# A change to a kernel

A Trainium2 kernel in raw Bass. Each change is traced through the code before it is run; then its result is given, and at the end why.

## The inputs

From the reference program:

~~~python
kernel_name = 'mk_seq_postln_d1_jaxref_r8_310f0e'
~~~

The reference program's inputs, by name, type and shape:

~~~text
L0_attn_x: float32 [16, 512, 128]
L0_attn_Wq: float32 [128, 128]
L0_attn_Wk: float32 [128, 128]
L0_attn_Wv: float32 [128, 128]
L0_attn_Wo: float32 [128, 128]
L0_attn_G1: float32 [128, 8]
L0_attn_G2: float32 [8, 128]
L0_attn_gamma: float32 [128]
L0_attn_beta: float32 [128]
L0_attn_theta: float32 [16, 1, 8]
L0_ffn_router_w: float32 [8, 128]
L0_ffn_rg: float32 [8, 128, 512]
L0_ffn_ru: float32 [8, 128, 512]
L0_ffn_rd: float32 [8, 512, 128]
L0_ffn_sg: float32 [128, 1024]
L0_ffn_su: float32 [128, 1024]
L0_ffn_sd: float32 [1024, 128]
~~~

## The kernel

This version passes the check below. Parts that the changes do not touch are left out, as marked.

~~~python
import concourse.bass as bass
from concourse import mybir
from contextlib import ExitStack
f32 = mybir.dt.float32
f32r = mybir.dt.float32r
bf16 = mybir.dt.bfloat16
i32 = mybir.dt.int32
u32 = mybir.dt.uint32
ALU = mybir.AluOpType
ACT = mybir.ActivationFunctionType
AX = mybir.AxisListType
P = 128
D = 128
B, S = 16, 512
# ... lines 15 to 27 left out
DIRECT = 10
# ... lines 29 to 36 left out
def build(nc, x, wqk, wvg, g1t, g2, wo, gamma, beta, theta, rwt, rg, ru, rd, sg, su, sd, out):
# ... lines 38 to 40 left out
    with ctx:
# ... lines 42 to 51 left out
        before = sb("before", [P, P], bf16)
# ... lines 53 to 167 left out
        once_ld = (sem("queries_doubled"), sem("keys_doubled"))
# ... lines 169 to 185 left out
        a_xhi = sem("xhi_ready"); a_silu = sem("silu_ready"); a_v = sem("v_ready"); a_th = sem("gate_ready")
        a_kt = sem("kt_ready"); a_out = sem("out_copied"); a_x1T = sem("x1T_ready"); a_tw = sem("route_tanh")
        v_xlo = sem("xlo_ready"); v_qk = sem("qk_turned"); v_mask = sem("energies_masked"); v_S = sem("state_masked")
        v_y = sem("gated"); v_bn = sem("stats"); v_ag = sem("moments"); v_lm = sem("means_negated"); v_ve = sem("variance_eps"); v_ln = sem("ln_steps")
        v_x1 = sem("x1_ready"); v_lg = sem("logits_copied"); v_rt = sem("route_steps"); v_M = sem("choices_ready")
        v_gap = sem("gap_ready"); v_slot = sem("slots_ready"); v_pos = sem("positions_read")
        v_e0 = sem("first_expert_noted"); v_tok = sem("tokens_noted")
        v_M2 = sem("mean_square_steps"); v_P = sem("slot_steps")
        g_c1 = sem("shift1"); g_c2 = sem("shift2"); a_nm = sem("gated_normed"); g_xb = sem("x_beta"); g_r1 = sem("rstd1"); g_r2 = sem("rstd2")
        g_fill = sem("dispatch_table_filled"); g_sc = (sem("rows_dispatched_even"), sem("rows_dispatched_odd"))
        g_q0 = (sem("first_q_by_head_first"), sem("first_q_by_head_second")); g_qm = (sem("q_by_head_first"), sem("q_by_head_second"))
        sp_x1 = sem("sums_stored"); xs_free = sem("sums_kept")
        e_ld = sem("expert_weights_loaded"); e_ldx = sem("expert_rows_loaded"); e_xT = sem("e_transposed"); e_gt = sem("e_gate"); e_gu = sem("e_up"); e_dn = sem("e_down")
        e_hi = sem("e_xhi"); e_lo = sem("e_xlo"); e_silu = sem("e_silu"); e_h = sem("e_hidden"); e_y = sem("e_copied")
        e_w = sem("e_weights_split"); s_ld = sem("shared_loaded"); sd_ld = sem("shared_down_loaded_again"); s_w = sem("shared_split")
        e_ix = sem("e_goal_steps"); e_goal = sem("e_goals")
        e_sc = (sem("e_scattered_even"), sem("e_scattered_odd"))
        m_ld = [sem(f"m_loaded{i}") for i in range(NB)]; m_st = [sem(f"m_stored{i}") for i in range(NB)]
        m_x1 = (sem("x1_loaded_even"), sem("x1_loaded_odd")); m_x1T = sem("m_x1_transposed"); m_a = sem("m_x1T_ready"); m_half = sem("m_last_half_down"); m_sum = sem("m_last_sum"); m_o2 = sem("m_last_rows")
        pe_again = sem("rows_turned_again")
        m_s = sem("m_shift"); sp_x1b = sem("x1_stored")
        m_bn = sem("m_stats"); m_ag = sem("m_moments"); m_ve = sem("m_variance_eps"); m_r = sem("m_rstd"); m_o = sem("m_normed")
        def need(eng, s, value):
            if value > 0:
                eng.wait_ge(s, value)
        def last(n):
            return min(n, B - 1)
        def within(b, lo, hi):
            return lo <= b <= hi
        def stage1(eng, step, blocks=range(-1, B)):
            for b in blocks:
                step(b, b % 2)
        def shared_turn(b):
            if 2 <= b < DIRECT + 2:
                return b - 2
            return None
        def spare_turn(b, k):
            return 2 * (b - DIRECT - 2) + k
        def dispatches(n):
            return P * (n // 2) if n > 1 else 0
        def loads_of_q(b):
            return P * b + P // 2 if b >= 0 else 0
        def q_by_head(eng, par, g2, h, loaded):
            rows = slice(16 * h, 16 * h + 16)
            eng.dma_start(QM[rows, g2, h % 2].rearrange("p t c n -> p (t c n)"),
                          QT[rows, par, g2].rearrange("p t n -> p (t n)")).then_inc(loaded, 16)
        products = KT[:, 0].rearrange("p i (a b) -> p i a b", b=FINE)
        coarse = [sines[:, i, 0:2 * COARSE].rearrange("p (t a) -> p t a", t=2).unsqueeze(3).broadcast_to([P, 2, COARSE, FINE])
                  for i in (0, 1)]
        fine = [sines[:, i, 2 * COARSE:PARTS].rearrange("p (t b) -> p t b", t=2).unsqueeze(2).broadcast_to([P, 2, COARSE, FINE])
                for i in (0, 1)]
        def down_T(q):
            return sf[:, (8 * q + 7) % SF]
        def gates_before(b, c):
            q = shared_turn(b)
            if q is not None:
                return 8 * q + (0, 1, 3, 6)[c]
            if not no_ffn(b):
                return 0
            return 8 * SPARE + spare_turn(b, 0) + ((0, 0, 1, 2) if b == DIRECT + 2 else (1, 2, 2, 2) if b == B - 1 else (1, 1, 2, 2))[c]
        def masks_before_spare(b, k):
            if b == DIRECT + 2:
                return 8 * b + (3, 5)[k]
            return 8 * b + ((-1, 1) if b == B - 1 else (-1, 3))[k]
        def normed_by_act(b):
            return shared_turn(b) is not None
        def normed_before(b):
            return min(max(b - 2, 0), DIRECT)
# ... lines 254 to 260 stand in the diff
            return (UB if n == 1 else PB[0])[:]
        def position_bank(b):
            if no_ffn(b):
                return (UB[:] if b < B - 1 else PB[1])[:, 0:8 * NC]
            return SBK[:, P:P + 8 * NC]
        def stage2(eng, step):
            for e in range(E):
                step(e, e % 2)
        def stage3(eng, group):
            for g in range(LATE + 1):
                group(g)
        def late(i):
            return (B - 4, B - 3, B - 1)[i]
        SPARE, RELOADED, AGAIN = DIRECT, DIRECT + 1, DIRECT + 2
        def rows_stored(b):
            return sum(16 if k < DIRECT + 4 else 32 for k in range(DIRECT + 2, b + 1) if k != B)
        EARLY_SUMS = [m for m in range(B) if m not in [late(i) for i in range(LATE)]]
        JOBS = [[(m, False) for m in EARLY_SUMS[0:3]]]
        for g in range(1, LATE):
            JOBS.append([(late(g - 1), True)] + [(m, False) for m in EARLY_SUMS[5 * g - 2:5 * g + 3]])
        JOBS.append([(late(LATE - 1), True)])
        FIRST_JOB = [sum(len(x) for x in JOBS[:g]) for g in range(LATE + 1)]
        ALL_JOBS = [j for x in JOBS for j in x]
        block = ctx.enter_context(nc.Block())
        @block.sync
        def _(sp):
            theta_v = theta.rearrange("(h t d) i -> t h d i", t=2, d=HD)
            sp.dma_start(theta_s[0::2], theta_v[0]).then_inc(ld_t, 16)
            sp.dma_start(theta_s[1::2], theta_v[1]).then_inc(ld_t, 16)
            sp.dma_start(xin[:, 0], x_v[0]).then_inc(ld_x, 16)
            sp.dma_start(sq[:, 0], wqk).then_inc(ld_q, 16)
            for dst, src in [(g1t_s, g1t), (g2_s, g2), (wvg_s[:, 0:D], wvg)]:
                sp.dma_start(dst, src).then_inc(ld_g, 16)
            for dst, src in [(bet[:], beta.rearrange("(o d) -> o d", o=1).broadcast_to([P, D])), (wo_s[:], wo), (rwt_s[:], rwt),
                             (gam[:], gamma.rearrange("(o d) -> o d", o=1).broadcast_to([P, D]))]:
                sp.dma_start(dst, src).then_inc(ld_w, 16)
            sp.wait_ge(ld_x, 16)
            sp.dma_start(xin[:, 1], x_v[1]).then_inc(ld_x, 16)
            sp.dma_start(sraw[0], sg).then_inc(s_ld, 16)
            sp.dma_start(sraw[1], su).then_inc(s_ld, 16)
            sp.dma_start(sraw[2].rearrange("p (f d) -> p f d", d=D), sd.rearrange("(f p) d -> p f d", p=P)).then_inc(s_ld, 16)
            sp.wait_ge(c_pool, 1)
            sp.sem_inc(xs_free, 2)
            def load_weights(e, par):
                sp.dma_start(wraw[:, par, 0], rg[e]).then_inc(e_ld, 16)
                sp.dma_start(wraw[:, par, 1], ru[e]).then_inc(e_ld, 16)
                sp.dma_start(wd[:, par], rd[e].rearrange("(f p) d -> p f d", p=P)).then_inc(e_ld, 16)
            def load_rows(e, par):
                sp.dma_start(xg[:, par], xg_r[e]).then_inc(e_ldx, 16)
            xg_r = xg_d.rearrange("(e p j) d -> e p j d", e=E, p=P)
            def step(b, par):
                if within(b, 0, 13):
                    need(sp, ld_x, 16 * (b + 2))
                    need(sp, pe_xT, b + 1)
                    need(sp, g_xb, b + 1)
                    sp.dma_start(xin[:, par], x_v[b + 2]).then_inc(ld_x, 16)
                if no_ffn(b) or b == B + 1:
                    need(sp, v_x1, 4 * (b - 1))
                    sp.dma_start(sum_b[b - 2].rearrange("p (c d) -> p c d", c=NC), x1[:, par, :, 0:D]).then_inc(sp_x1b, 16)
                    if b < DIRECT + 4:
                        sp.wait_ge(sp_x1b, rows_stored(b))
                        sp.dma_start(x1t[:, par].rearrange("p c d -> p (c d)"), sum_b[b - 2]).then_inc(m_x1[par], 16)
                    else:
                        n = [late(i) for i in range(LATE)].index(b - 2)
                        sp.dma_start(x1_d[n].rearrange("p (c d) -> p c d", c=NC), x1[:, par, :, 0:D]).then_inc(sp_x1b, 16)
                        sp.wait_ge(sp_x1b, rows_stored(b))
                def double(f, fp, i):
                    need(sp, a_silu, 4 * f + 2 * i + 2)
# ... lines 329 to 333 left out
                    for g2 in (0, 1):
                        rows = sq[P // 2 * g2:P // 2 * (g2 + 1), i]
                        for t2 in (0, 1):
                            if i == 0:
                                sp.dma_start(QT[t2::2, fp, :, g2], rows.rearrange("p (t n) -> p t n", t=2)).then_inc(once_ld[0], 16)
                            else:
                                sp.dma_start(KT[t2::2, fp, g2], rows).then_inc(once_ld[1], 16)
# ... lines 341 to 345 left out
                if projected_once(b + 1):
                    double(b + 1, 1 - par, 0)
                if shared_turn(b - 1) is not None:
                    keep_sum(shared_turn(b - 1), shared_turn(b - 1))
                if projected_once(b + 1):
                    double(b + 1, 1 - par, 1)
                if within(b, -1, 14):
# ... lines 353 to 359 left out
                if b == B:
# ... lines 361 to 363 left out
                    keep_sum(SPARE, DIRECT)
                if b == B + 1:
                    keep_sum(RELOADED, DIRECT + 1)
# ... lines 367 to 373 left out
            def step(e, par):
                if within(e, 0, E - 2):
# ... lines 376 to 379 left out
                if within(e, 0, E - 3):
# ... lines 381 to 414 left out
        def _(gp):
# ... lines 416 to 477 left out
            def step(b, par):
# ... lines 479 to 523 left out
                if 3 <= b < DIRECT + 2:
                    q = shared_turn(b)
# ... lines 526 to 542 left out
                elif b == DIRECT + 2:
# ... lines 544 to 556 left out
                elif DIRECT + 2 < b < B - 1:
# ... lines 558 to 591 left out
                if within(b, 1, B):
                    need(gp, v_ve, 2 * b)
                    g.tensor_tensor(rr[:, 1 - par], vq[:], minus_half[:].rearrange("p (a c) -> p a c", a=2),
                                    ALU.pow).then_inc(g_r2, 1)
                    if normed_by_act(b):
                        need(gp, g_r2, b)
                        g.tensor_tensor(centred2[:], less_mean2[:], rr[:, 1 - par, 0], ALU.mult).then_inc(g_c2, 1)
                if within(b, -1, 14) and not DIRECT + 1 < b < B - 2:
                    input_and_bias(f)
                if b == 0:
                    gp.wait_ge(s_ld, 48)
                    for i in (0, 1):
                        split_shared(i)
                if b >= B - 1:
                    dispatch(b, range(b == B - 1, 2 * NC))
            stage1(gp, step, range(-1, B + 2))
            gp.wait_ge(pe_vg, 2 * B)
            gp.wait_ge(pe_dn, SPARE + 1)
            def split(k, kp):
                for i in (0, 1):
                    need(gp, e_ld, 48 * (k + 1))
                    g.tensor_copy(we_hi[:, kp, i], wraw[:, kp, i]).then_inc(e_w, 1)
                    need(gp, e_w, 4 * k + 2 * i + 1)
                    g.tensor_tensor(we_lo[:, kp, i], wraw[:, kp, i], we_hi[:, kp, i].bitcast(f32),
                                    ALU.subtract).then_inc(e_w, 1)
            split(0, 0)
            gp.wait_ge(sp_x1, 16 * EARLY)
            gp.wait_ge(sp_x1b, rows_stored(B + 1))
            def step(e, par):
                if within(e, 0, E - 2):
                    split(e + 1, 1 - par)
                need(gp, e_goal, e + 1)
                need(gp, e_sc[1 - par], 8 * CT * (e + par))
                for n, (t0, cnt) in enumerate(GROUPS):
                    need(gp, e_y, 3 * e + n + 1)
                    for t in range(t0, t0 + cnt):
                        g.indirect_dma_start(out=sum_d, out_offset=bass.IndirectOffsetOnAxis(ap=goal_i[:, par, t:t + 1], axis=0),
                                             in_=ye[:, par, t, :], in_offset=None, bounds_check=NT - 1,
                                             oob_is_err=False, compute_op=ALU.add).then_inc(e_sc[par], 16)
            stage2(gp, step)
            def group(g):
                for n in range(FIRST_JOB[g], FIRST_JOB[g] + len(JOBS[g])):
                    i = n % NB
                    need(gp, m_ve, 2 * (n + 1))
                    need(gp, m_o, 4 * (n - NB + 1))
                    nc.gpsimd.tensor_tensor(rs3[:, i], ve[:], minus_half[:, 0:NC], ALU.pow).then_inc(m_r, 1)
                    need(gp, m_r, n + 1)
                    nc.gpsimd.tensor_tensor(shift[:, i], minus_mean[:, i], rs3[:, i], ALU.mult).then_inc(m_s, 1)
            stage3(gp, group)
        @block.scalar
        def _(act):
            a = nc.scalar
            act.wait_ge(c_pool, 1)
            a.activation(warm[:], zeros[:, 0:1], ACT.Silu).then_inc(c_warm, 1)
            def clear(t, count):
                return a.activation(t.rearrange("p (a n) -> p a n", n=P), zeros[:].unsqueeze(1).broadcast_to([P, count // P, P]), ACT.Copy)
            clear(VP[:, 0].rearrange("p c n -> p (c n)"), 4 * 512).then_inc(z_vp, 1)
            act.wait_ge(ld_q, 16)
            hi_by_copy, raw_by_copy = by_copy(wqk_hi), sq[:, 0].rearrange("p (h t d) -> p h t d", t=2, d=HD)
            a.activation(hi_by_copy, raw_by_copy, ACT.Copy).then_inc(a_wq, 1)
            def silu(f, par, i):
                if projected_once(f):
                    need(act, pe_qk, 4 * f + 2 * i + 2)
                    need(act, v_qk, 4 * f)
                    need(act, once_ld[i], 64 * (f - 3))
                    a.activation(sq[:, i], PB[i][:], ACT.Silu).then_inc(a_silu, 2)
# ... lines 658 to 665 stand in the diff
            def copy_out(b, c, par):
                need(act, pe_av, 4 * b + c + 1)
                need(act, pe_wo, b - 1)
                a.activation(oT[:, par, P * c:P * (c + 1)].rearrange("p (s n) -> p s n", s=2), AV2[:, :, T * c:T * (c + 1)],
                             ACT.Copy).then_inc(a_out, 1)
            def values(f, par, i):
                need(act, pe_vg, 2 * f + i + 1)
                need(act, pe_av, 4 * (f - 1))
                for c in (0, 1):
                    src = PB[i][:, 256 * c:256 * c + D].rearrange("p (j i d) -> p j i d", j=4, i=4)
                    a.activation(vp_view(par, 2 * i + c), src, ACT.Copy).then_inc(a_v, 1)
                need(act, v_y, f - 1)
                src = PB[i][:].rearrange("p (c n) -> p c n", c=2)[:, :, D:2 * D]
                dst = th[:, par].rearrange("p (c n) -> p c n", c=NC)[:, 2 * i:2 * i + 2]
                a.activation(dst, src, ACT.Tanh, scale=0.5).then_inc(a_th, 1)
            def shared_silu(b, f, q=None):
                q = shared_turn(b) if q is None else q
                if q is not None:
                    n = 8 * q + f
                    need(act, pe_gt, n + 1)
                    need(act, v_hl, n - SF + 1)
                    a.activation(sf[:, n % SF], GB[:], ACT.Silu).then_inc(a_sf, 1)
            def hidden_hi(b, f, q=None):
                q = shared_turn(b) if q is None else q
                if q is not None:
                    n = 8 * q + f
                    need(act, v_h, n + 1)
                    if f == 0:
                        need(act, pe_dn, q)
                    a.activation(hs_hi[:, f], sf[:, n % SF], ACT.Copy).then_inc(a_hh, 1)
            def copy_down(q):
                need(act, pe_dn, q + 1)
                need(act, pe_dT, q)
                a.activation(down_T(q), UB[:], ACT.Copy).then_inc(a_dT, 1)
            def normed(b):
                need(act, g_c1, normed_before(b + 1))
                need(act, v_ln, 8 * (b - 1))
                for c in range(NC):
                    a.activation(wv[:, c], y2[:, c], ACT.Identity, scale=rs[:, c:c + 1], bias=centred1[:, c:c + 1]).then_inc(a_nm, 1)
            def scaled(b, buf):
                need(act, g_c2, normed_before(b + 1))
                need(act, g_sc[(b - 1) % 2], dispatches(b - 1))
                need(act, sp_x1b, rows_stored(b - 1))
                for c in range(NC):
                    a.activation(x1[:, buf, c, 0:D], s1[:, c], ACT.Identity, scale=rr[:, buf, 0, c:c + 1],
                                 bias=centred2[:, c:c + 1]).then_inc(v_x1, 1)
            def step(b, par):
                f, fp = b + 1, 1 - par
                front, core = within(b, -1, 14), within(b, 0, B - 1)
                def input_hi(n=f):
                    need(act, pe_xT, n + 1)
                    need(act, pe_vg, 2 * n)
                    a.activation(xhi[:, 0], input_bank(n), ACT.Copy).then_inc(a_xhi, 1)
                def rows_turned():
                    need(act, pe_x1T, b - 1)
                    a.activation(x1T[:], PB[1][:], ACT.Copy).then_inc(a_x1T, 1)
                def rows_hi():
                    need(act, a_x1T, b - 1)
                    a.activation(xhi[:, 1], x1T[:], ACT.Copy).then_inc(a_x1h, 1)
                def keys_by_token():
                    for i in (0, 1):
                        need(act, pe_kt, 2 * f + i + 1)
                        need(act, pe_S, NS * (f - 1))
                        a.activation(Kt[:, fp, 2 * i:2 * i + 2], PB[i][:].rearrange("p (c n) -> p c n", c=2),
                                     ACT.Copy).then_inc(a_kt, 1)
                def opening():
# ... lines 732 to 740 left out
                    for i in range(4):
                        silu(f, fp, i)
# ... lines 743 to 747 left out
                def first_blocks():
# ... lines 749 to 754 left out
                    silu(f, fp, 0)
                    if b == 0:
                        silu(f, fp, 1)
                    copy_out(b, 0, par)
                    if b > 0:
                        silu(f, fp, 1)
                    silu(f, fp, 2)
                    copy_out(b, 1, par)
                    silu(f, fp, 3)
                    if b == 0:
                        act.wait_ge(c_pool, 25)
                        a.activation(before[:], before_f, ACT.Copy).then_inc(a_bf, 1)
                        act.wait_ge(z_vp, 2)
                    values(f, fp, 0)
                    values(f, fp, 1)
                    copy_out(b, 2, par)
                    keys_by_token()
                def with_feed_forward():
                    if b == 2:
                        input_hi()
                    copy_out(b - 1, 3, 1 - par)
                    if b > 2:
                        scaled(b - 1, par)
                        input_hi()
                        rows_turned()
                        rows_hi()
                        if shared_turn(b - 1) is not None:
                            copy_down(shared_turn(b - 1))
                        silu(f, fp, 0)
                    else:
                        silu(f, fp, 0)
                        rows_turned()
                        rows_hi()
                    copy_out(b, 0, par)
                    shared_silu(b, 0)
                    silu(f, fp, 1)
                    hidden_hi(b, 0)
                    shared_silu(b, 1)
                    second_choice(b, par)
                    hidden_hi(b, 1)
                    copy_out(b, 1, par)
                    shared_silu(b, 2)
                    values(f, fp, 0)
                    hidden_hi(b, 2)
                    shared_silu(b, 3)
                    shared_silu(b, 4)
                    hidden_hi(b, 3)
                    normed(b)
                    hidden_hi(b, 4)
                    copy_out(b, 2, par)
                    shared_silu(b, 5)
                    values(f, fp, 1)
                    hidden_hi(b, 5)
                    keys_by_token()
                    shared_silu(b, 6)
                    shared_silu(b, 7)
                    hidden_hi(b, 6)
                    hidden_hi(b, 7)
                def with_spare_pairs():
                    s0, s1 = spare_turn(b, 0), spare_turn(b, 1)
                    if b == DIRECT + 2:
                        copy_out(b - 1, 3, 1 - par)
                        scaled(b - 1, par)
                        input_hi()
                        copy_down(shared_turn(b - 1))
                    else:
                        input_hi()
                        copy_out(b - 1, 3, 1 - par)
                        shared_silu(b, s0, SPARE)
                    silu(f, fp, 0)
                    if b == DIRECT + 2:
                        rows_turned()
                        rows_hi()
                        copy_out(b, 0, par)
# ... lines 829 to 836 stand in the diff
                        copy_out(b, 2, par)
                    else:
                        hidden_hi(b, s0, SPARE)
                        silu(f, fp, 1)
                        copy_out(b, 0, par)
                        shared_silu(b, s1, SPARE)
# ... lines 843 to 850 stand in the diff
                    if b == DIRECT + 2:
                        shared_silu(b, s1, SPARE)
                    keys_by_token()
                    second_choice(b, par)
                    if b == DIRECT + 2:
                        hidden_hi(b, s1, SPARE)
                def last_block():
                    s0, s1 = spare_turn(b, 0), spare_turn(b, 1)
                    shared_silu(b, s0, SPARE)
                    copy_out(b - 1, 3, 1 - par)
                    hidden_hi(b, s0, SPARE)
                    copy_out(b, 0, par)
                    shared_silu(b, s1, SPARE)
                    rows_turned()
                    copy_out(b, 1, par)
                    hidden_hi(b, s1, SPARE)
                    copy_out(b, 2, par)
                    second_choice(b, par)
                if b == -1:
                    opening()
                elif b < 2:
                    first_blocks()
                elif b < DIRECT + 2:
                    with_feed_forward()
                elif b < B - 1:
                    with_spare_pairs()
                else:
                    last_block()
            def second_choice(b, par):
                need(act, v_gap, b - 1)
                a.activation(x1[:, par, :, D + 2], gapr[:], ACT.Tanh, scale=0.5).then_inc(a_tw, 1)
            def vp_view(par, c):
                v = VP[:, par, c]
                return bass.AP(tensor=v.tensor, offset=v.offset, ap=[list(v.ap[0]), [128, 4], [40, 4], [1, 8]])
            stage1(act, step)
            def spread_silu(r, f):
                n = 8 * r + f
                need(act, pe_gt, n + 1)
                need(act, v_h, n - 1)
                if r == RELOADED and f == 0:
                    need(act, v_hl, 8 * RELOADED)
                a.activation(sf[:, f % 2], (GB[:], EB2[:, 0])[f % 2], ACT.Silu).then_inc(a_sf, 1)
            copy_down(SPARE)
            copy_out(B - 1, 3, 1)
            act.wait_ge(pe_again, 1)
            act.wait_ge(pe_up, 8 * RELOADED)
            a.activation(xhi[:, 1], OB[:], ACT.Copy).then_inc(a_x1h, 1)
            for f in range(3):
                spread_silu(RELOADED, f)
            act.wait_ge(pe_x1T, B - 1)
            a.activation(x1T[:], PB[1][:], ACT.Copy).then_inc(a_x1T, 1)
            for f in range(3, 6):
                spread_silu(RELOADED, f)
            second_choice(B, 0)
            spread_silu(RELOADED, 6)
            spread_silu(RELOADED, 7)
            act.wait_ge(pe_again, 2)
            act.wait_ge(pe_up, 8 * AGAIN)
            a.activation(xhi[:, 1], OB[:], ACT.Copy).then_inc(a_x1h, 1)
            act.wait_ge(pe_x1T, B)
            a.activation(x1T[:], PB[1][:], ACT.Copy).then_inc(a_x1T, 1)
            second_choice(B + 1, 1)
            for f in range(8):
                spread_silu(AGAIN, f)
            def split_late(r, n):
# ... lines 916 to 920 left out
            def step(e, par):
# ... lines 922 to 940 left out
                if within(e, 0, E - 2):
                    split(e + 1, 1 - par, (0, 1))
                group(1)
                if within(e, 0, E - 2):
# ... lines 945 to 950 left out
            def group(g):
# ... lines 952 to 974 left out
                if within(g, 0, LATE - 2):
# ... lines 976 to 980 left out
        def _(dve):
# ... lines 982 to 1017 left out
            def turn(f, fp, i):
                dst = QT[:, fp, :, i] if i < 2 else KT[:, fp, i % 2]
                if projected_once(f):
                    need(dve, once_ld[i // 2], 64 * (f - 2))
# ... lines 1022 to 1024 left out
                need(dve, a_silu, 4 * f + i + 1)
# ... lines 1026 to 1034 left out
            def mask(b, par, c):
                if within(b, 0, B - 1):
# ... lines 1037 to 1042 left out
            def mask_state(b, k):
                if within(b, 0, B - 1) and k < NS:
# ... lines 1045 to 1057 left out
            def shared_hidden(b, f, q=None):
                q = shared_turn(b) if q is None else q
                if q is not None:
# ... lines 1061 to 1064 left out
            def hidden_lo(b, f, q=None):
                q = shared_turn(b) if q is None else q
                if q is not None:
# ... lines 1068 to 1171 left out
            def step(b, par):
                f, fp = b + 1, 1 - par
                front = within(b, -1, 14)
                back, route = within(b, 1, B), within(b, 2, B + 1)
# ... lines 1176 to 1220 left out
                def with_feed_forward():
                    mask_state(b, 0)
                    if shared_turn(b - 1) is not None:
# ... lines 1224 to 1229 left out
                    if shared_turn(b - 1) is None:
# ... lines 1231 to 1233 left out
                    if shared_turn(b - 1) is not None:
# ... lines 1235 to 1237 left out
                    if shared_turn(b - 1) is not None:
# ... lines 1239 to 1271 left out
                def with_spare_pairs():
                    s0, s1 = spare_turn(b, 0), spare_turn(b, 1)
                    mask_state(b, 0)
                    if b == DIRECT + 2:
# ... lines 1276 to 1377 left out
                elif b < DIRECT + 2:
# ... lines 1379 to 1431 left out
            def step(e, par):
# ... lines 1433 to 1477 left out
                if within(e, 0, E - 2):
                    split(e + 1, 1 - par, (0, 1))
                group(1)
                if within(e, 0, E - 2):
# ... lines 1482 to 1489 left out
            def group(g):
# ... lines 1491 to 1553 left out
                for f in range(8):
# ... lines 1555 to 1560 left out
                    if within(g, 1, LATE - 1) and f in (2, 5):
                        stats(n + 1 + f // 5)
                    if within(g, 1, LATE - 1) and f in (3, 6):
                        spread(n + 1 + f // 6)
                if within(g, 0, LATE - 2):
# ... lines 1566 to 1571 left out
        def _(pe):
# ... lines 1573 to 1578 left out
            def project(f, i):
                bank = i % 2
                once = projected_once(f)
                if i == 0:
                    need(pe, a_xhi, f + 1)
                    need(pe, v_xlo, f + 1)
                    if f == 1:
                        need(pe, a_kt, 1)
                elif i == 1:
                    if f - 1 > DIRECT + 2:
                        need(pe, a_kt, 2 * f)
                    elif shared_turn(f - 1) is not None:
                        need(pe, v_lg, f - 2)
                    else:
                        need(pe, a_x1T, f - 2)
                    if f == 0:
                        pe.wait_ge(a_g, 1)
                elif i == 2:
                    need(pe, a_silu, 4 * f + 1)
                    need(pe, v_y, f - 1)
                else:
                    need(pe, a_silu, 4 * f + 2)
                    need(pe, v_lg, f - 2)
                cols = slice(P * i, P * (i + 1))
                if once:
                    cols = slice(2 * P * i, 2 * P * (i + 1), 2)
                    three(PB[bank][:], wqk_hi[:, cols], wqk_lo[:, cols], xhi[:, 0], xlo[:, 0]).then_inc(pe_qk, 2)
                    return
                three(PB[bank][:], wqk_hi[:, cols], wqk_lo[:, cols], xhi[:, 0], xlo[:, 0]).then_inc(pe_qk, 1)
# ... lines 1608 to 1651 left out
            def step(b, par):
                f, fp = b + 1, 1 - par
                front, core = within(b, -1, 14), within(b, 0, B - 1)
                back, route = within(b, 1, B), within(b, 2, B + 1)
# ... lines 1656 to 1675 left out
                def state(c, i):
# ... lines 1677 to 1679 left out
                    if k == 0:
                        need(pe, a_kt, 2 * b + 2)
                        need(pe, a_v, 4 * b + 4)
                        if b <= DIRECT + 2:
# ... lines 1684 to 1693 left out
                def shared_gate(f, q=None):
                    q = shared_turn(b) if q is None else q
# ... lines 1696 to 1707 left out
                def shared_up(f, q=None):
                    q = shared_turn(b) if q is None else q
# ... lines 1710 to 1720 left out
                def states_and_out(c):
# ... lines 1722 to 1727 left out
                    if c == 1 and shared_turn(b - 1) is not None:
                        down_back(shared_turn(b - 1), UB)
# ... lines 1730 to 1744 left out
                def values_projected(i):
                    need(pe, a_silu, 4 * f + 4 if projected_once(f) else 4 * f + 3 + i)
                    if projected_once(f):
# ... lines 1748 to 1764 left out
                def opening():
# ... lines 1766 to 1770 left out
                    for i in range(4):
                        project(f, i)
# ... lines 1773 to 1776 left out
                def first_blocks():
# ... lines 1778 to 1780 left out
                    project(f, 0)
# ... lines 1782 to 1784 left out
                    if b == 0:
                        project(f, 1)
                    states_and_out(1)
                    if b > 0:
                        project(f, 1)
                    energies_and_state(1)
                    project(f, 2)
                    states_and_out(2)
                    project(f, 3)
                    energies_and_state(2)
                    values_projected(0)
                    values_projected(1)
                    states_and_out(3)
                    keys_turned()
                    energies_and_state(3)
                def with_feed_forward():
                    if b == 2:
                        input_turned()
                        states_and_out(0)
                        project(f, 0)
                        energies_and_state(0)
                        turn_x1(b, par)
                        states_and_out(1)
                    else:
                        states_and_out(0)
                        down_by_column(shared_turn(b - 1), range(3))
                        input_turned()
                        turn_x1(b, par)
                        energies_and_state(0)
                        down_by_column(shared_turn(b - 1), range(3, 8))
                        project(f, 0)
                        states_and_out(1)
                    logits(b)
                    shared_gate(0)
                    project(f, 1)
                    shared_up(0)
                    energies_and_state(1)
                    project_out(b)
                    shared_pair(1)
                    states_and_out(2)
                    shared_gate(2)
                    values_projected(0)
                    shared_up(2)
                    energies_and_state(2)
                    shared_pair(3)
                    shared_pair(4)
                    states_and_out(3)
                    shared_gate(5)
                    values_projected(1)
                    shared_up(5)
                    energies_and_state(3)
                    keys_turned()
                    positions(b)
                    shared_pair(6)
                    shared_pair(7)
                def with_spare_pairs():
                    s0, s1 = spare_turn(b, 0), spare_turn(b, 1)
                    if b == DIRECT + 2:
                        states_and_out(0)
                        down_by_column(shared_turn(b - 1), range(3))
                        input_turned()
                        energies_and_state(0)
                        down_by_column(shared_turn(b - 1), range(3, 8))
                    else:
                        input_turned()
                        states_and_out(0)
                        shared_pair(s0, SPARE)
                        energies_and_state(0)
                    project(f, 0)
                    if b == DIRECT + 2:
                        turn_x1(b, par)
                        states_and_out(1)
                        project(f, 1)
                        project_out(b)
                        energies_and_state(1)
# ... lines 1860 to 1867 stand in the diff
                        states_and_out(3)
                        shared_pair(s1, SPARE)
                    else:
                        project(f, 1)
                        states_and_out(1)
                        project_out(b)
                        energies_and_state(1)
                        shared_gate(s1, SPARE)
                        turn_x1(b, par)
# ... lines 1877 to 1885 stand in the diff
                    energies_and_state(3)
                    keys_turned()
                    positions(b)
                def last_block():
                    s0, s1 = spare_turn(b, 0), spare_turn(b, 1)
                    shared_gate(s0, SPARE)
                    states_and_out(0)
                    shared_up(s0, SPARE)
                    energies_and_state(0)
                    project_out(b)
                    states_and_out(1)
                    shared_pair(s1, SPARE)
                    turn_x1(b, par)
                    energies_and_state(1)
                    logits(b)
                    down_by_column(SPARE, (0, 1))
                    states_and_out(2)
                    down_by_column(SPARE, (2, 3))
                    energies_and_state(2)
                    down_by_column(SPARE, (4,))
                    positions(b)
                    states_and_out(3)
                    down_by_column(SPARE, (5,))
                    energies_and_state(3)
                    down_by_column(SPARE, (6, 7))
                if b == -1:
                    opening()
                elif b < 2:
                    first_blocks()
                elif b < DIRECT + 2:
                    with_feed_forward()
                elif b < B - 1:
                    with_spare_pairs()
                elif b == B - 1:
                    last_block()
            def turn_x1(b, par):
                need(pe, v_x1, 4 * (b - 1))
                need(pe, a_kt, 2 * last(b) + 2)
                if DIRECT + 2 < b < B - 1:
                    need(pe, a_silu, 4 * b + 6)
                need(pe, v_lg, b - 2)
                if b == B:
                    need(pe, v_pos, b)
                for c in range(NC):
                    ins = t.transpose(PB[1][:, P * c:P * (c + 1)], x1[:, par, c, 0:D], ident[:])
                ins.then_inc(pe_x1T, 1)
            def project_out(b):
                need(pe, a_out, 4 * b)
                need(pe, a_silu, 4 * last(b + 1) + 1)
                need(pe, v_y, b - 1)
                if b == 1:
                    pe.wait_ge(ld_w, 4 * 16)
                for c in range(NC):
                    ins = t.matmul(PB[0][:, P * c:P * (c + 1)], oT[:, (b - 1) % 2, P * c:P * (c + 1)], wo_s[:],
                                   start=True, stop=True)
                ins.then_inc(pe_wo, 1)
            def logits(b):
                need(pe, a_x1T, b - 1)
                need(pe, a_silu, 4 * last(b + 1) + (0 if shared_turn(b) is not None else 2))
                for c in range(NC):
                    ins = t.matmul(PB[1][:, 8 * c:8 * c + 8], x1T[:, P * c:P * (c + 1)], rwt_s[:], start=True, stop=True)
                ins.then_inc(pe_lg, 1)
            def positions(b):
                need(pe, v_M, 6 * (b - 2) + 3)
                if no_ffn(b):
                    need(pe, v_h, 8 * SPARE + spare_turn(b, 1) + 1)
                    need(pe, v_lg, b - 1)
                else:
                    need(pe, v_S, NS * (last(b) + 1))
                o = position_bank(b)
                t.matmul(o.rearrange("p (c e) -> p c e", c=NC), ones[:], seen[:].unsqueeze(1).broadcast_to([P, NC, 8]),
                         start=True, stop=False)
                mf = mb[:].rearrange("p c e -> p (c e)")
                for k in (1, 2, 3):
                    t.matmul(o[:, 8 * k:8 * NC], ones[:], mf[:, 0:8 * (NC - k)], start=False, stop=False,
                             skip_group_check=True)
                t.matmul(o, before[:], mf, start=False, stop=True).then_inc(pe_pos, 1)
            def three_r(dst, tok):
                t.matmul(dst, xhi[:, 0, tok], wvg_hi, start=True, stop=False)
                t.matmul(dst, xhi[:, 0, tok], wvg_lo, start=False, stop=False)
                return t.matmul(dst, xlo[:, 0, tok], wvg_hi, start=False, stop=True)
            def v_rows(par, c, half, j, tok):
                v = VP[tok, par, c]
                return bass.AP(tensor=v.tensor, offset=v.offset + 256 * half + 128 * j, ap=[list(v.ap[0]), [40, 4], [1, 8]])
            stage1(pe, step)
            def spread_pair(r, f):
                n = 8 * r + f
                ff = slice(P * f, P * (f + 1))
                if f == 0:
                    need(pe, a_x1h, r + 1)
                    need(pe, v_x1l, r + 1)
                if r == RELOADED and f < 2:
                    (need(pe, a_sf, n), need(pe, v_mask, 8 * B))[f]
                need(pe, a_sf, n - 1)
                three((GB[:], EB2[:, 0])[f % 2], ws_hi[:, 0, ff], ws_lo[:, 0, ff], xhi[:, 1], xlo[:, 1]).then_inc(pe_gt, 1)
                need(pe, v_h, n - 1)
                if f == 0:
                    if r == RELOADED:
                        need(pe, a_dT, r)
                    else:
                        need(pe, v_xs, r)
                three((UB[:], EB2[:, 1])[f % 2], ws_hi[:, 1, ff], ws_lo[:, 1, ff], xhi[:, 1], xlo[:, 1]).then_inc(pe_up, 1)
            def spread_down(r, cs):
                need(pe, v_h, 8 * r + 7)
                need(pe, sd_ld, 16)
                for c in cs:
                    for f in range(8):
                        if c == 0 and f == 7:
                            need(pe, v_h, 8 * (r + 1))
                        ins = t.matmul(UB[:, P * c:P * (c + 1)], hs[:, f, P * c:P * (c + 1)], sd_s[:, f],
                                       start=(f == 0), stop=(f == 7))
                if NC - 1 in cs:
                    ins.then_inc(pe_dn, 1)
            def turn_again(k, rows):
                need(pe, a_x1h, RELOADED + k)
                need(pe, v_x1l, RELOADED + k)
                for c in range(NC):
                    ins = t.transpose(OB[:, P * c:P * (c + 1)], rows[:, c, 0:D], ident[:])
                ins.then_inc(pe_again, 1)
            from_states(B - 1, 1, 3)
            attend(B - 1, 1, 3)
            pe.wait_ge(m_x1[1], 16)
            turn_again(0, x1t[:, 1])
            project_out(B)
            for f in range(3):
                spread_pair(RELOADED, f)
            turn_x1(B, 0)
# ... lines 2013 to 2036 left out
            def step(e, par):
# ... lines 2038 to 2075 left out
                if within(e, 0, E - 2):
                    turn_rows(e + 1, 1 - par, (0, 1))
                gate_up(1)
                if within(e, 0, E - 2):
# ... lines 2080 to 2088 left out
            def group(g):
# ... lines 2090 to 2103 left out
                if within(g, 0, LATE - 2):
# ... lines 2105 to 2140 left out
~~~

## The check

Each version is built for the chip and then run in the instruction-level simulator with its race detector on. The run must end, and the outputs must be finite and agree with the reference within bounds. A version can fail by a data race, a semaphore race, a deadlock, NaN or inf, wrong values, a read of memory that it has not written, or a refusal by the build. The simulator fills memory that was never written with NaN and refuses most reads of bytes that still belong to an earlier tile. The race detector takes semaphore waits and drains, with what follows from them, as order. Queue order serves between TensorE's matmuls and transposes, except in the row-tile case below; on another engine it does not order a compute instruction's write after an earlier compute instruction's read, whatever the distance. It also counts as data races, when nothing orders them, two engines on one PSUM bank and 32-partition quadrant, reads included; two matmuls from different row tiles of one tiling mode into one bank and quadrant; and two Pool instructions in which different Q7 cores both read or both write the same 16 partitions, the cores being counted from each operand's start partition. A wait on an engine's compute instruction covers its earlier compute instructions. Most reads of SBUF or PSUM bytes last written under another tensor's name are refused, padding included.

## Change 1, to the kernel above

~~~diff
--- before.py
+++ after.py
@@ -254,7 +254,7 @@
         def by_copy(w):
             return w.rearrange("p (h d t) -> p h t d", t=2, d=HD)
         def projected_once(f):
-            return within(f, 3, DIRECT + 2)
+            return within(f, 3, B - 1)
         def no_ffn(b):
             return DIRECT + 2 <= b < B
         def input_bank(n):
@@ -658,8 +658,6 @@
                     return
                 need(act, pe_qk, 4 * f + i + 1)
                 need(act, v_qk, 4 * f + i - 1)
-                if f == DIRECT + 3:
-                    need(act, once_ld[i % 2], 64 * DIRECT)
                 if f == 0 and i == 0:
                     act.wait_ge(v_wq, 1)
                 a.activation(sq[:, i % 2], PB[i % 2][:], ACT.Silu).then_inc(a_silu, 1)
@@ -829,8 +827,6 @@
                         silu(f, fp, 1)
                         copy_out(b, 1, par)
                         shared_silu(b, s0, SPARE)
-                        silu(f, fp, 2)
-                        silu(f, fp, 3)
                         values(f, fp, 0)
                         hidden_hi(b, s0, SPARE)
                         values(f, fp, 1)
@@ -843,8 +839,6 @@
                         rows_turned()
                         copy_out(b, 1, par)
                         hidden_hi(b, s1, SPARE)
-                        silu(f, fp, 2)
-                        silu(f, fp, 3)
                         values(f, fp, 0)
                         copy_out(b, 2, par)
                         values(f, fp, 1)
@@ -1860,8 +1854,6 @@
                         logits(b)
                         states_and_out(2)
                         shared_pair(s0, SPARE)
-                        project(f, 2)
-                        project(f, 3)
                         energies_and_state(2)
                         values_projected(0)
                         values_projected(1)
@@ -1877,9 +1869,7 @@
                         shared_up(s1, SPARE)
                         states_and_out(2)
                         logits(b)
-                        project(f, 2)
                         energies_and_state(2)
-                        project(f, 3)
                         values_projected(0)
                         states_and_out(3)
                         values_projected(1)
~~~

### Trace

1. The hunks in order:
   - `projected_once` now covers f = 3..15 instead of 3..12, so f = 13, 14, 15 (steps b = 12, 13, 14) change path.
   - `silu` loses its one-off wait on `once_ld` at f = 13.
   - In ScalarE's `with_spare_pairs`, `silu(f, fp, 2)` and `silu(f, fp, 3)` go from both branches.
   - In TensorE's `with_spare_pairs`, `project(f, 2)` and `project(f, 3)` go from both branches.
   - Touched: PB[0], PB[1], sq, QT, KT, `pe_qk`, `a_silu`, `once_ld`, `v_qk`, and every wait counted in these.

2. Does the removed `once_ld` wait leave sq unprotected? For f = 13 the once branch holds `need(act, once_ld[i], 64 * (f - 3))`, which is 640. The removed value was 64 * DIRECT = 640. The ten earlier turns f = 3..12 give 4 × 16 = 64 each, so 640 covers them all. This closes.

3. Do the totals still add up? Each once projection does `.then_inc(pe_qk, 2)` and each once silu `.then_inc(a_silu, 2)`. Two of each per f give 4, as four single steps did. For f = 13, `a_silu` goes 52, 54, 56. Block totals hold; the intermediate values have a new meaning: 54 used to mean silus 0 and 1 were finished, and now means only silu 0.

4. Operands: `cols = slice(2 * P * i, 2 * P * (i + 1), 2)` takes 128 columns for i = 0 and 1, and output stays one PB bank. The doubling in sync is guarded by `projected_once(b + 1)`, so it follows to b = 14. `need(sp, a_silu, 4 * f + 2 * i + 2)` gives 54 and 56 at f = 13, which the two silus meet.

5. Which waits use an intermediate `a_silu`? `project_out` asks 4 * last(b + 1) + 1, 53 at b = 12. It writes PB[0], and silu 0, its reader, raises the count to 54. That closes. `values_projected` asks 4f + 4 for once blocks, 56, which covers both silus.

6. `logits(b)` asks `4 * last(b + 1) + (0 if shared_turn(b) is not None else 2)`. At b = 12 `shared_turn` is None, so it asks 54. TensorE's order is `project(f, 0)`, `turn_x1`, `states_and_out(1)`, `project(f, 1)`, `project_out(b)`, `energies_and_state(1)`, `logits(b)`. So `project(13, 1)` fills PB[1], and logits then writes `PB[1][:, 8 * c:8 * c + 8]`. Is `silu(13, fp, 1)`, which reads `PB[1][:]`, finished by then?

7. ScalarE's order at b = 12 is `silu(f, fp, 0)`, `rows_turned`, `rows_hi`, `copy_out(b, 0)`, `silu(f, fp, 1)`, `copy_out(b, 1)`. Silu 0 alone brings `a_silu` to 54. The other wait in logits, `a_x1T` >= 11, is met by `rows_turned`, also before silu 1. `project_out` needs `a_out` 48, which precedes silu 0. No printed wait between `project(13, 1)` and logits covers silu 1. The body of `energies_and_state` is left out, so a transitive order there cannot be excluded. On the printed lines, TensorE writes PB[1] with ScalarE's read unordered.

8. The same count in `turn_x1`: `if DIRECT + 2 < b < B - 1: need(pe, a_silu, 4 * b + 6)`. At b = 13 this is 58, and f = 14 starts at 56, so silu(14, 0) meets it. TensorE has already issued `project(14, 1)` into PB[1] and now transposes into PB[1]. Its other waits are `v_x1` 48, `a_kt` 28 and `v_lg` 11; `a_kt` 28 belongs to f = 13's keys. The b = 14 case is alike, with 62. At b = 13, logits itself is safer, since `rows_turned` follows silu 1 there.

9. The removed `project(f, 3)` also carried `need(pe, v_lg, f - 2)`, which kept PB[1] until the logits were copied. At b = 12, `values_projected(1)` follows logits. Whether it has its own `v_lg` wait is in left-out lines.

10. Could a cycle come first? At b = 13 sync waits `v_x1` 48 before `double(14, ...)`, while the turn on VectorE now waits `once_ld`. If VectorE turns before writing x1, this locks. Its order in `with_spare_pairs` is left out, so this remains possible only, and it lies a step later than the PB[1] conflict.

11. The Trainium skill's PSUM page says the hardware does not arbitrate TensorE writes against ScalarE reads in one bank and quadrant. The forecast is a race on PB[1], first at b = 12 between `logits` and `silu(13, fp, 1)`, again in `turn_x1` at b = 13 and 14. A deadlock is the runner-up.

Verdict before the run: it fails with a data race (chance of passing: 6 in 100).

### Result

The version failed with a data race.

~~~text
PsumBankConflict: PSUM bank conflict (core 0): PE WRITE(bank1) and the earlier Activation READ(bank1) both use PSUM bank 5, partitions 0-31, and nothing orders them: the earlier instruction is Activation instruction #492 and engine PE is only synchronized with Activation instructions through #491.
Prior Instruction I-3726 : ACT Activation out=[dt.float32@sq_set+512:[[1024, 128], [1, 512]]] in=[dt.float32@bank1_set:[[512, 128], [1, 512]], 0, 1, 0] func=ActivationFunctionType.Silu  update:S[silu_ready]+=2
Current Instruction I-14027 :  PE Matmult wait:S[silu_ready]>=54 out=[dt.float32@bank1_set:[[512, 128], [1, 8]]] in=[dt.float32@rwt_s_set:[[8, 128], [1, 8]], dt.float32@x1T_set:[[512, 128], [1, 128]]] start_tensor_calc=True stop_tensor_calc=True tile_size=(128, 128) tile_position=(0, 0) 
~~~

## Trying a fix

Steps 6 to 8 found it: `silu_ready` 54 reaches activation #491, while `bank1` is read by #492. `logits` must ask 4f + 4; `turn_x1` shares the slip in its count and is raised to 4b + 8. Against step 10's likely cycle, the first doubling goes before sync's `v_x1` wait.

~~~diff
--- before.py
+++ after.py
@@ -315,14 +315,4 @@
                     need(sp, g_xb, b + 1)
                     sp.dma_start(xin[:, par], x_v[b + 2]).then_inc(ld_x, 16)
-                if no_ffn(b) or b == B + 1:
-                    need(sp, v_x1, 4 * (b - 1))
-                    sp.dma_start(sum_b[b - 2].rearrange("p (c d) -> p c d", c=NC), x1[:, par, :, 0:D]).then_inc(sp_x1b, 16)
-                    if b < DIRECT + 4:
-                        sp.wait_ge(sp_x1b, rows_stored(b))
-                        sp.dma_start(x1t[:, par].rearrange("p c d -> p (c d)"), sum_b[b - 2]).then_inc(m_x1[par], 16)
-                    else:
-                        n = [late(i) for i in range(LATE)].index(b - 2)
-                        sp.dma_start(x1_d[n].rearrange("p (c d) -> p c d", c=NC), x1[:, par, :, 0:D]).then_inc(sp_x1b, 16)
-                        sp.wait_ge(sp_x1b, rows_stored(b))
                 def double(f, fp, i):
                     need(sp, a_silu, 4 * f + 2 * i + 2)
@@ -346,4 +336,14 @@
                 if projected_once(b + 1):
                     double(b + 1, 1 - par, 0)
+                if no_ffn(b) or b == B + 1:
+                    need(sp, v_x1, 4 * (b - 1))
+                    sp.dma_start(sum_b[b - 2].rearrange("p (c d) -> p c d", c=NC), x1[:, par, :, 0:D]).then_inc(sp_x1b, 16)
+                    if b < DIRECT + 4:
+                        sp.wait_ge(sp_x1b, rows_stored(b))
+                        sp.dma_start(x1t[:, par].rearrange("p c d -> p (c d)"), sum_b[b - 2]).then_inc(m_x1[par], 16)
+                    else:
+                        n = [late(i) for i in range(LATE)].index(b - 2)
+                        sp.dma_start(x1_d[n].rearrange("p (c d) -> p c d", c=NC), x1[:, par, :, 0:D]).then_inc(sp_x1b, 16)
+                        sp.wait_ge(sp_x1b, rows_stored(b))
                 if shared_turn(b - 1) is not None:
                     keep_sum(shared_turn(b - 1), shared_turn(b - 1))
@@ -1913,5 +1913,5 @@
                 need(pe, a_kt, 2 * last(b) + 2)
                 if DIRECT + 2 < b < B - 1:
-                    need(pe, a_silu, 4 * b + 6)
+                    need(pe, a_silu, 4 * b + 8)
                 need(pe, v_lg, b - 2)
                 if b == B:
@@ -1932,5 +1932,5 @@
             def logits(b):
                 need(pe, a_x1T, b - 1)
-                need(pe, a_silu, 4 * last(b + 1) + (0 if shared_turn(b) is not None else 2))
+                need(pe, a_silu, 4 * last(b + 1) + (0 if shared_turn(b) is not None else 4))
                 for c in range(NC):
                     ins = t.matmul(PB[1][:, 8 * c:8 * c + 8], x1T[:, P * c:P * (c + 1)], rwt_s[:], start=True, stop=True)
~~~

At b = 12 `logits` now waits for 56, which only `silu(13, fp, 1)` reaches; at b = 13 and 14 `turn_x1` waits for 60 and 64. At b = 13 and 14 ScalarE issues those silus before the `rows_turned` that needs `turn_x1`, and at b = 12 TensorE issues `turn_x1` and `project(13, 1)` before `logits`, so the counts make no cycle. The total of 64 covers the last block. The moved store keeps its waits. Left-out waits in `double`, VectorE's order and `values_projected` remain the risk, so passing is only somewhat likely. Chance of passing: 57 in 100.

The patched version passed the check.

The run confirms the two raised waits together with the moved store in the simulator; the patched version was not run on a chip. The raised wait in `logits` cures the reported race, and the change stays whole. The sentence above that ties 54 to activation #491 is wrong: `silu(13, fp, 0)` reaches 54, and `rows_turned`, `rows_hi` and `copy_out(12, 0, par)` stand between it and #492, so a wait in left-out lines must order TensorE through #491. The move answers a guess at VectorE's left-out order, which step 10 called only possible, not likely; no run showed that cycle. It adds order: from b = 12 to 14 sync's store now also waits for silu 0 of the next block, giving up that overlap. Neither it nor `turn_x1` was tested alone.

## Why change 1 failed

In the first kernel each silu of block 13 added 1, so 52 + 2 meant that silus 0 and 1 were both finished, and this protected the bank. In the changed version `silu(13, fp, 0)` alone reaches 54, so `logits` could write PB[1] before `silu(13, fp, 1)` had read it.

The deciding rule is in the message: a TensorE write and a ScalarE read in one bank and quadrant must be ordered; the Trainium skill's PSUM page says that on the chip they must not coincide. A chip would be harmed as well: it could raise `PSUM_COLLISION`, or silu 1 could read logits in place of its projection.

The trace in hindsight. Steps 6 and 7 decided it, resting on the count in step 3.

Step 10's lock stays unproven. The race ended the first run at b = 12, and the patched version passed with the store moved, so neither run shows whether VectorE turns before it writes x1. At b = 12 sync already waits `v_x1` 44 before `double(13, ...)` in the failing version, but ScalarE's `scaled(b - 1, par)` supplies that count ahead of `silu(f, fp, 0)`; from 48 on no printed ScalarE line raises `v_x1`.

The body of `energies_and_state`, left out in step 7, gave no order behind `silu(13, fp, 1)`, as the message shows. The `turn_x1` suspicion in step 8 recounts correctly (58 and 62 are met by silu 0), but left-out waits before it could cover silu 1 (at b = 13 and 14 `copy_out(b, 0, par)` follows silu 1, so a wait on that copy would), and no run shows it alone. The patched version has the raised wait there.

For the simulator, the passing run answers the doubt in step 9 about `v_lg`: `values_projected(1)` raised no conflict.

To carry over. When a change replaces several single semaphore increments by fewer larger ones, recompute every wait on an intermediate value, not only the totals: check which instruction's completion now reaches each threshold and whether the bank's last reader is covered.
